# A change to a kernel

A Trainium2 kernel in raw Bass for eight cores. Each change is traced through the code before it is run; then its result is given, and at the end why.

## The inputs

From the reference program:

~~~python
kernel_name = 'mk_prb_d1_jaxref_1024_ba21f0'
def setup_inputs(seed: int = 0):
    np.random.seed(seed)
    _w = jnp.asarray
    def _L0_attn_setup():
        import jax, jax.numpy as jnp
        import numpy as np
        D_MODEL = 1024
        N_HEADS = 16
        HEAD_DIM = D_MODEL // N_HEADS
        ROPE_BASE = 10000.0
        def _rope_tables(T, dtype=jnp.float32):
            half = HEAD_DIM // 2
            inv_freq = 1.0 / ROPE_BASE ** (jnp.arange(0, HEAD_DIM, 2, dtype=jnp.float32) / HEAD_DIM)
            t = jnp.arange(T, dtype=jnp.float32)
            freqs = jnp.einsum('i,j->ij', t, inv_freq)
            return (jnp.cos(freqs).astype(dtype), jnp.sin(freqs).astype(dtype))
        def _apply_rotary(x, cos, sin):
            B, T, H, D = x.shape
            xr = x.reshape(B, T, H, D // 2, 2)
            x0, x1 = (xr[..., 0], xr[..., 1])
            c = cos[None, :, None, :]
            s = sin[None, :, None, :]
            out = jnp.stack([x0 * c - x1 * s, x0 * s + x1 * c], axis=-1)
            return out.reshape(B, T, H, D)
        key = jax.random.key(seed)
        ks = jax.random.split(key, 5)
        x = jax.random.normal(ks[0], (4, 1024, D_MODEL), dtype=jnp.float32)
        init = 1.0 / np.sqrt(D_MODEL)
        Wq = jax.random.uniform(ks[1], (D_MODEL, D_MODEL), jnp.float32, -init, init)
        Wk = jax.random.uniform(ks[2], (D_MODEL, D_MODEL), jnp.float32, -init, init)
        Wv = jax.random.uniform(ks[3], (D_MODEL, D_MODEL), jnp.float32, -init, init)
        Wo = jax.random.uniform(ks[4], (D_MODEL, D_MODEL), jnp.float32, -init, init)
        return {'x': x, 'Wq': Wq, 'Wk': Wk, 'Wv': Wv, 'Wo': Wo}
    _L0_attn_in = _L0_attn_setup()
    def _L0_ffn_setup():
        import jax, jax.numpy as jnp
        import numpy as np
        EMB_DIM = 1024
        HIDDEN = int(2 / 3 * 4 * EMB_DIM)
        NUM_EXPERTS = 8
        TOP_K = 2
        B, S = (4, 1024)
        key = jax.random.key(seed)
        ks = jax.random.split(key, 5)
        sc = 1.0 / np.sqrt(EMB_DIM)
        sh = 1.0 / np.sqrt(HIDDEN)
        return {'x': jax.random.normal(ks[0], (B, S, EMB_DIM), dtype=jnp.float32), 'Wg': jax.random.normal(ks[1], (NUM_EXPERTS, EMB_DIM), dtype=jnp.float32) * sc, 'W1': jax.random.normal(ks[2], (NUM_EXPERTS, HIDDEN, EMB_DIM), dtype=jnp.float32) * sc, 'W2': jax.random.normal(ks[3], (NUM_EXPERTS, HIDDEN, EMB_DIM), dtype=jnp.float32) * sc, 'W3': jax.random.normal(ks[4], (NUM_EXPERTS, EMB_DIM, HIDDEN), dtype=jnp.float32) * sh}
    _L0_ffn_in = _L0_ffn_setup()
    _d = {
        "L0_attn_x": _L0_attn_in["x"],
        "L0_attn_Wq": _L0_attn_in["Wq"],
        "L0_attn_Wk": _L0_attn_in["Wk"],
        "L0_attn_Wv": _L0_attn_in["Wv"],
        "L0_attn_Wo": _L0_attn_in["Wo"],
        "L0_ffn_Wg": _L0_ffn_in["Wg"],
        "L0_ffn_W1": _L0_ffn_in["W1"],
        "L0_ffn_W2": _L0_ffn_in["W2"],
        "L0_ffn_W3": _L0_ffn_in["W3"],
    }
    _x0 = _d["L0_attn_x"]
    _d["L0_attn_x"] = jax.random.normal(jax.random.fold_in(jax.random.key(seed), 1), (8, 2048, 1024), dtype=_x0.dtype)
    del _x0
    return _d
~~~

## The kernel

This version passes the check below. Parts that the changes do not touch are left out, as marked.

~~~python
import contextlib
import numpy as np
import concourse.bacc as bacc
import concourse.bass as bass
import concourse.mybir as mybir
from concourse.bass_utils import run_bass_kernel_spmd
F32 = mybir.dt.float32
BF16 = mybir.dt.bfloat16
I32 = mybir.dt.int32
AF = mybir.ActivationFunctionType
ALU = mybir.AluOpType
AX = mybir.AxisListType
T = 2048
D = 1024
KC = 8
NB = 16
NT = 4
NHP = 8
E = 8
HCH = 22
EPS = 1e-5
SCALE = 0.125
NBLK = 39
SLOTS = NBLK * 128
NPAIR = 20
NGRP = 5
HG = ((0, 6), (6, 12), (12, 17), (17, 22))
NQUAD = 10
NH = 8
NPT = 10
LAG = 2
# ... lines 32 to 39 stand in the diff
A_V = 98304
A_AO = 131584
A_W = 164352
A_PT = 180736
A_C1 = 190976
# ... lines 45 to 51 stand in the diff
A_W12 = (0, 112640)
A_W3 = ([145408 + c * 8192 for c in range(6)],
        [0, 8192, 16384, 24576, 112640, 120832])
A_SCR = 202752
A_HQ = (194560, 129024, 200704)
A_CMB = 145408
def n_ch(p):
    return (ORDER[p] + 4) // 4 if p < NB else 0
def groups_until(p, h):
    return sum(NH * n_ch(i) for i in range(p)) + h * n_ch(p)
def group_at(g):
    p = sum(groups_until(i, NH) <= g for i in range(NB))
    g -= groups_until(p, 0)
    return p, g // n_ch(p), g % n_ch(p)
def quad_blocks(q):
    return range(q * 4, min(q * 4 + 4, NBLK))
NPAIRS = HCH * NPAIR
NUNIT = 8 * NBLK
CH_HALF = sum(NH * n_ch(q) + 1 for q in range(NB))
GR_HALF = sum(NH * n_ch(q) for q in range(NB))
def build_nc():
    nc = bacc.Bacc("TRN2", target_bir_lowering=False)
    dt = nc.dram_tensor
    x_in = dt("x", [T, D], F32, kind="ExternalInput").ap()
    wqk_l = dt("wqk_l", [2, 128, 8192], F32, kind="ExternalInput").ap()
    wv_l = dt("wv_l", [128, 8192], F32, kind="ExternalInput").ap()
    wo_r = dt("wo_r", [NHP, 128, 1024], F32, kind="ExternalInput").ap()
    wg_r = dt("wg_r", [128, 64], F32, kind="ExternalInput").ap()
    w12_l = dt("w12_l", [HCH, KC, 128, 2048], F32, kind="ExternalInput").ap()
    w3_l = dt("w3_l", [2, HCH, 128, 4096], F32, kind="ExternalInput").ap()
# ... lines 82 to 86 left out
    out = dt("out", [T, D], F32, kind="ExternalOutput").ap()
    xg = dt("xg", [SLOTS, D], BF16).ap()
    hid_d = dt("hid_d", [HCH, 128, SLOTS], BF16).ap()
    y_d = [dt(f"y_d{h}", [SLOTS, 512], F32).ap() for h in range(2)]
    res_d = dt("res_d", [T, D], F32).ap()
    mr_d = dt("mr_d", [2 * NB, NH, 256], BF16).ap()
    w3_b = dt("w3_b", [2, HCH, 128, 4096], BF16).ap()
    with contextlib.ExitStack() as ctx:
# ... lines 95 to 97 left out
        def at(name, shape, dtype, off):
            return nc.alloc_sbuf_tensor_at(name, shape, dtype, offset=base + off)
        xn = at("xn", [128, KC * T], BF16, A_XN)
        xt = [at(f"xt{b}", [128, D], F32, A_QA + b * 4096) for b in range(NB)]
        xnr = at("xnr", [128, NB * D], BF16, A_AO)
        xnf = [at(f"xnf{i}", [128, D], F32, A_PT + i * 4096) for i in range(2)]
        zt = at("zt", [128, D], BF16, A_PT + 8192)
        rt = [at(f"rt{i}", [128, 136], F32, A_TMP + 6144 + i * 544) for i in range(12)]
        rcs = at("rcs", [128, 560], F32, A_TMP + 6144 + 6528)
        bns = at("bns", [128, NB * 12], F32, A_TMP + 6144 + 8768)
        lnst = at("lnst", [128, 128], F32, A_TMP + 6144 + 9536)
        wgr = at("wgr", [128, 64], F32, A_TMP + 6144 + 10048)
        cst = at("cst", [128, 512], F32, A_TMP)
        snt = at("snt", [128, 1024], F32, A_TMP + 2048)
        t1 = at("t1", [128, 1024], F32, A_TMP + 6144)
        t2 = at("t2", [128, 1024], F32, A_TMP + 10240)
        qkr = [at(f"qkr{i}", [128, 1024], BF16, A_TMP + 14336 + i * 2048) for i in range(2)]
        qa = at("qa", [128, NH * T], BF16, A_QA)
# ... lines 116 to 122 stand in the diff
        tri = at("tri_s", [128, 256], BF16, A_C1)
        i128f = at("i128f", [128, 128], F32, A_C1 + 512)
        cmx = at("cmx", [128, 128], F32, A_C1 + 1024)
        nm = at("nm", [128, 32], F32, A_C1 + 1536)
        rinv = at("rinv", [128, 8], F32, A_C1 + 1664)
        mrow = at("mrow", [8, 256], BF16, A_C1 + 1728)
        i128b = at("i128b", [128, 128], BF16, A_KEEP)
# ... lines 130 to 136 stand in the diff
        w12 = [[at(f"w12_{s}_{k}", [128, 2048], BF16, A_W12[s] + k * 4096) for k in range(KC)]
               for s in range(2)]
        sil = [at(f"sil{i}", [128, 256], F32, A_SCR + i * 1024) for i in range(2)]
        hid = [at(f"hid{i}", [128, 256], BF16, A_SCR + 2048 + i * 512) for i in range(4)]
        hst = [at(f"hst{i}", [128, 1024], BF16, A_SCR + 4096 + i * 2048) for i in range(2)]
        w3 = [[at(f"w3_{s}_{c}", [128, 4096], BF16, A_W3[s][c]) for c in range(6)]
              for s in range(2)]
        hq = [at(f"hq{i}", [128, 6 * 512], BF16, A_HQ[i]) for i in range(3)]
        yac = at("yac", [128, NBLK * 512], F32, A_XG)
        ya = [at(f"ya{i}", [128, 512], F32, 135168 + i * 2048) for i in range(2)]
        yb = [at(f"yb{i}", [128, 512], F32, 139264 + i * 2048) for i in range(2)]
        rb = [at(f"rb{i}", [128, 512], F32, (143360, 206848)[i]) for i in range(2)]
        ya2 = [at(f"yat{i}", [128, 512], F32, A_CMB + i * 2048) for i in range(8)]
        yb2 = [at(f"ybt{i}", [128, 512], F32, A_CMB + 16384 + i * 2048) for i in range(8)]
        rb2 = [at(f"rbt{i}", [128, 512], F32, A_CMB + 32768 + i * 2048) for i in range(8)]
        pp = en(nc.psum_tensor("pp", [128, 4096], F32))
        def sem(n):
            return en(nc.semaphore(n))
        c_i128f, c_tri, c_wgr, c_rc = sem("c_i128f"), sem("c_tri"), sem("c_wgr"), sem("c_rc")
# ... lines 156 to 164 stand in the diff
        d_w3 = (sem("d_w30"), sem("d_w31"))
        d_hq = [sem(f"d_hq{i}") for i in range(3)]
        d_y = sem("d_y")
        d_cv = [sem(f"d_cv{i}") for i in range(8)]
        d_g = (sem("d_g0"), sem("d_g1"))
        d_g2 = [sem(f"d_g2{i}") for i in range(8)]
        d_rb = (sem("d_rb0"), sem("d_rb1"))
        d_rb2 = [sem(f"d_rb2{i}") for i in range(8)]
        d_out = (sem("d_out0"), sem("d_out1"))
        d_out2 = [sem(f"d_out2{i}") for i in range(8)]
        g_zero, g_ones = sem("g_zero"), sem("g_ones")
        v_step = sem("v_step")
        v_var, v_xn, v_xnf = sem("v_var"), sem("v_xn"), sem("v_xnf")
        v_mask, v_dm, v_rt = sem("v_mask"), sem("v_dm"), sem("v_rt")
        a_sd, a_xnr, a_xn, a_e2 = sem("a_sd"), sem("a_xnr"), sem("a_xn"), sem("a_e2")
        p_xt, p_gate, p_rank = sem("p_xt"), sem("p_gate"), sem("p_rank")
        p_qk, p_qt, p_v, p_s1, p_s2, p_pv = (sem("p_qk"), sem("p_qt"), sem("p_v"), sem("p_s1"),
                                             sem("p_s2"), sem("p_pv"))
        v_rps, v_rp, v_mx, v_nm, v_ao = sem("v_rps"), sem("v_rp"), sem("v_mx"), sem("v_nm"), sem("v_ao")
        a_qt, a_v, a_ex, a_aot = sem("a_qt"), sem("a_v"), sem("a_ex"), sem("a_aot")
        p_aot, p_wo, v_wo = sem("p_aot"), sem("p_wo"), sem("v_wo")
        p_h, p_tp, a_sil, a_ev, v_hid = sem("p_h"), sem("p_tp"), sem("a_sil"), sem("a_ev"), sem("v_hid")
        p_y, v_y, v_cmb = sem("p_y"), sem("v_y"), sem("v_cmb")
        block = en(nc.Block())
        xn_kt = xn[:].rearrange("p (k t) -> p k t", k=KC)
        qa_ht = qa[:].rearrange("p (h t) -> p h t", h=NH)
        ka_ht = ka[:].rearrange("p (h t) -> p h t", h=NH)
        va_bh = va[:].rearrange("p (b h c) -> p b h c", b=NB, h=16)
        ao_bh = ao[:].rearrange("p (b h c) -> p b h c", b=NB, h=16)
        xgT_ks = xgT[:].rearrange("p (k t) -> p k t", k=KC)
        yac_jn = yac[:].rearrange("p (j n) -> p j n", j=NBLK)
        gate_ps = pp[:, 3584:3712]
# ... lines 197 to 202 stand in the diff
                    e.dma_start(xt[b][:], x_in[b * 128:(b + 1) * 128, :]).then_inc(d_x[g], 16)
                if g == 0:
                    e.dma_start(wgr[:], wg_r).then_inc(c_wgr, 16)
            e.dma_start(rcs[:], rc_in).then_inc(c_rc, 16)
            e.dma_start(cst[:], ct_in).then_inc(c_ct, 16)
            e.dma_start(snt[:], st_in).then_inc(c_st, 16)
            e.wait_ge(g_zero, 1)
            for j in range(NBLK):
                e.dma_start(xg[j * 128:(j + 1) * 128, :], zt[:]).then_inc(d_zero, 16)
            for half in range(2):
# ... lines 213 to 218 stand in the diff
                    e.wait_ge(d_mw, 16 * (half * NB + p + 1))
                    if half == 1 and p == 0:
                        e.wait_ge(d_qz, 16)
                    qb = ORDER[p]
                    e.dma_start(qa_ht[64:66, :, qb * 128:(qb + 1) * 128],
                                mr_d[half * NB + p].rearrange("h (r t) -> r h t", r=2)).then_inc(d_mr[p % 2], 16)
# ... lines 225 to 241 stand in the diff
                    w = min(1024, SLOTS - gi * 1024)
# ... lines 243 to 248 stand in the diff
                    e.wait_ge(d_cv[0], 16 * HG[0][1])
# ... lines 250 to 272 stand in the diff
                e.wait_ge(d_out2[i], 16 * 2)
        @block.gpsimd
        def _(e):
            e.memset(zt[:], 0.0).then_inc(g_zero, 1)
            e.dma_start(i128b[:], i128_in).then_inc(c_i128b, 16)
            e.dma_start(tri[:], tri_in).then_inc(c_tri, 16)
            for i in range(4):
                e.dma_start(wqk[:, i * 2048:(i + 1) * 2048],
                            wqk_l[0, :, i * 2048:(i + 1) * 2048]).then_inc(d_wqk, 16)
            e.wait_ge(v_xn, NB)
            e.wait_ge(a_xnr, NB)
            e.wait_ge(p_xt, NB)
            e.wait_ge(g_zero, 1)
            e.memset(qa[64:128, :].bitcast(F32), 0.0).then_inc(g_ones, 1)
            e.wait_ge(g_ones, 1)
            e.memset(ka[64:128, :].bitcast(F32), ONES2).then_inc(g_ones, 1)
            e.wait_ge(g_ones, 2)
# ... lines 290 to 304 stand in the diff
                e.dma_start(w3_b[h, c], w3_l[h, c]).then_inc(d_cv[h * 4 + gh], 16)
# ... lines 306 to 336 stand in the diff
                    e.wait_ge(p_h, NPAIR * (c - 1))
                for k in range(KC):
                    e.dma_start(w12[c % 2][k][:], w12_l[c, k]).then_inc(d_w12[c % 2], 16)
            e.wait_ge(d_y, 16 * NQUAD)
            e.wait_ge(a_ev, HCH * NGRP)
            for i in range(2):
                e.wait_ge(d_hst[i], 16 * HCH * NGRP // 2)
            for tb in range(NB):
                if tb >= 2:
                    e.wait_ge(d_out[tb % 2], 16 * (tb // 2))
                e.indirect_dma_start(ya[tb % 2][:], None, y_d[0][:, :], bass.IndirectOffsetOnAxis(
                    ap=slots[:, tb:tb + 1], axis=0)).then_inc(d_g[tb % 2], 16)
                e.indirect_dma_start(yb[tb % 2][:], None, y_d[0][:, :], bass.IndirectOffsetOnAxis(
                    ap=slots[:, NB + tb:NB + tb + 1], axis=0)).then_inc(d_g[tb % 2], 16)
            e.wait_ge(p_y, 7 * NBLK)
            e.wait_ge(d_y, 16 * 2 * NQUAD)
            for tb in range(NB):
                if tb >= 8:
# ... lines 355 to 360 left out
        def _(e):
            e.wait_ge(c_i128f, 16)
            e.wait_ge(c_wgr, 16)
            def gate(b):
                e.wait_ge(v_xnf, b + 1)
                for kc in range(KC):
                    r = e.matmul(pp[:, 3584 + b * 8:3592 + b * 8],
                                 xnf[b % 2][:, kc * 128:(kc + 1) * 128],
                                 wgr[:, kc * 8:(kc + 1) * 8], start=kc == 0, stop=kc == KC - 1)
                r.then_inc(p_gate, 1)
            for b in range(NB):
# ... lines 372 to 375 left out
                for kc in range(KC):
# ... lines 377 to 391 left out
            reg_e = [e.alloc_register(f"blk{i}") for i in range(NBLK)]
            e.wait_ge(a_xn, NB)
# ... lines 394 to 397 left out
            def head_transposes(half, b):
                m = half * NB + b
                e.wait_ge(v_rp, m + 1)
# ... lines 401 to 404 left out
                    r = e.transpose(tp[0:64, (i % 8) * 128:(i % 8 + 1) * 128],
                                    qkr[m % 2][:, i * 64:(i + 1) * 64], i128b[:])
                r.then_inc(p_qt, 1)
            def project_qk(half):
                e.wait_ge(d_wqk, 64 * (half + 1))
                for b in range(NB):
                    m = half * NB + b
                    if b >= 2:
                        e.wait_ge(v_rps, m - 1)
                    for n in range(2):
                        o = (m % 2) * 1024 + n * 512
                        for k in range(KC):
                            r = e.matmul(pp[:, o:o + 512],
                                         xn[:, k * T + b * 128:k * T + (b + 1) * 128],
                                         wqk[:, k * 1024 + n * 512:k * 1024 + (n + 1) * 512],
                                         start=k == 0, stop=k == KC - 1)
                    r.then_inc(p_qk, 1)
                    if b > 0:
# ... lines 423 to 429 stand in the diff
                    e.wait_ge(a_v, b - 1)
                for n in range(2):
                    o = (b % 2) * 1024 + n * 512
# ... lines 433 to 439 stand in the diff
                e.reg_load(reg_e[i], tab[0:1, i:i + 1])
            n1 = 0
            n2 = 0
            npv = 0
            e.wait_ge(g_ones, 3)
            e.wait_ge(a_v, NB)
            def scores(p, h, c):
                nonlocal n1
                q = ORDER[p]
                w = min(512, (q + 1) * 128 - c * 512)
                last = c == n_ch(p) - 1
                o = (n1 % 3) * 512
                if n1 >= 3:
                    e.wait_ge(v_mx, n1 - 2)
                r = e.matmul(pp[:, o:o + w], qa_ht[:, h, q * 128:(q + 1) * 128],
                             ka_ht[:, h, c * 512:c * 512 + w], start=True, stop=not last)
                if last:
# ... lines 457 to 524 left out
            e.wait_ge(d_wo, 16 * NHP)
            e.wait_ge(v_mx, 2 * CH_HALF)
            def rows_out(b):
                e.wait_ge(a_aot, b + 1)
                if b >= 2:
                    e.wait_ge(v_wo, 2 * (b - 1))
                for n in range(2):
                    o = (b % 2) * 1024 + n * 512
                    for hp in range(NHP):
                        r = e.matmul(pp[:, o:o + 512], aot[b % 2][:, hp * 128:(hp + 1) * 128],
                                     wo[hp][:, n * 512:(n + 1) * 512],
                                     start=hp == 0, stop=hp == NHP - 1)
                    r.then_inc(p_wo, 1)
            e.wait_ge(a_ex, 2 * GR_HALF)
            for b in range(NB):
                e.wait_ge(v_ao, 4 * NB)
                if b >= 2:
                    e.wait_ge(a_aot, b - 1)
                tp = pp[:, (4 + b % 2) * 512:(5 + b % 2) * 512].bitcast(BF16)
                for hp in range(NHP):
                    r = e.transpose(tp[:, hp * 128:(hp + 1) * 128],
                                    ao[:, b * D + hp * 128:b * D + (hp + 1) * 128], i128b[:])
                r.then_inc(p_aot, 1)
                if b > 0:
                    rows_out(b - 1)
# ... lines 550 to 556 stand in the diff
                if pi % 4 == 0 and g >= 2:
                    e.wait_ge(a_ev, g - 1)
                e.wait_ge(v_hid, n + 1)
                tp = pp[:, (4 + g % 2) * 512:(5 + g % 2) * 512].bitcast(BF16)
                for j in range(min(2, NBLK - pi * 2)):
                    o = (pi % 4) * 256 + j * 128
                    r = e.transpose(tp[:, o:o + 128], hid[n % 4][:, j * 128:(j + 1) * 128], i128b[:])
                r.then_inc(p_tp, 1)
            for n in range(NPAIRS):
                c, pi = n // NPAIR, n % NPAIR
                if pi == 0:
                    e.wait_ge(d_w12[c % 2], 16 * KC * (c // 2 + 1))
                if n >= 4:
# ... lines 570 to 575 stand in the diff
                    po = (n % 4) * 512 + j * 256
                    for k in range(KC):
                        r = e.matmul(pp[:, po:po + 256],
                                     xgT[:, k * SLOTS + i * 128:k * SLOTS + (i + 1) * 128],
                                     w12[c % 2][k][:, bass.ds(v, 256)],
                                     start=k == 0, stop=k == KC - 1)
                r.then_inc(p_h, 1)
                if n >= 2:
                    transposes(n - 2)
            transposes(NPAIRS - 2)
            transposes(NPAIRS - 1)
            e.wait_ge(a_ev, HCH * NGRP)
            e.wait_ge(v_hid, NPAIRS)
            for h in range(2):
                for gh, (c0, c1) in enumerate(HG):
                    s = h * 4 + gh
                    n_prev = sum(HG[t % 4][1] - HG[t % 4][0] for t in range(s % 2, s + 1, 2))
                    e.wait_ge(d_w3[s % 2], 16 * n_prev)
                    for q in range(NQUAD):
                        n_quad = s * NQUAD + q
                        e.wait_ge(d_hq[n_quad % 3], 16 * (n_quad // 3 + 1))
                        for i in quad_blocks(q):
                            u = s * NBLK + i
# ... lines 599 to 601 left out
                            for c in range(c1 - c0):
                                e.compute_val(v * 2 + (base + A_W3[s % 2][c]))
                            bank = u % 6
                            for c in range(c1 - c0):
                                ho = c * 512 + (i % 4) * 128
                                r = e.matmul(pp[:, bank * 512:(bank + 1) * 512],
                                             hq[n_quad % 3][:, ho:ho + 128],
                                             w3[s % 2][c][:, bass.ds(v, 512)],
                                             start=c == 0, stop=c == c1 - c0 - 1)
                            r.then_inc(p_y, 1)
        @block.scalar
        def _(e):
            def rows(b):
                e.wait_ge(v_xn, b + 1)
                e.copy(xnr[:, b * D:(b + 1) * D], xt[b][:]).then_inc(a_xnr, 1)
            def cols(b):
                e.wait_ge(v_xnf, b + 1)
                e.copy(xn_kt[:, :, b * 128:(b + 1) * 128],
                       xnf[b % 2][:].rearrange("p (k t) -> p k t", k=KC)).then_inc(a_xn, 1)
# ... lines 621 to 634 left out
            def head_evicts(half, b):
                m = half * NB + b
                e.wait_ge(p_qt, m + 1)
# ... lines 638 to 642 left out
            for half in range(2):
                if half == 1:
                    e.wait_ge(p_s2, GR_HALF)
                    e.wait_ge(p_s1, CH_HALF)
                for b in range(NB):
                    head_evicts(half, b)
                if half == 0:
                    for b in range(NB):
                        e.wait_ge(p_v, b + 1)
                        o = (b % 2) * 1024
                        e.copy(va_bh[:, b, :, 0:64],
                               pp[:, o:o + 1024].rearrange("p (h c) -> p h c", h=16)).then_inc(a_v, 1)
                for p in range(NB):
                    for h in range(NH):
                        for c in range(n_ch(p)):
                            w = min(512, (ORDER[p] + 1) * 128 - c * 512)
                            e.wait_ge(p_s2, n2 + 1)
                            if n2 >= NPT:
                                e.wait_ge(p_pv, n2 - NPT + 1)
# ... lines 662 to 673 stand in the diff
                if g >= 2:
                    e.wait_ge(d_hst[g % 2], 16 * (g // 2))
                tp = pp[:, (4 + g % 2) * 512:(5 + g % 2) * 512].bitcast(BF16)
                e.copy(hst[g % 2][:, 0:w], tp[:, 0:w]).then_inc(a_ev, 1)
            e.wait_ge(v_wo, 2 * NB)
            for n in range(NPAIRS):
                w = min(2, NBLK - (n % NPAIR) * 2)
                e.wait_ge(p_h, n + 1)
                if n >= 2:
                    e.wait_ge(v_hid, n - 1)
                hv = pp[:, (n % 4) * 512:(n % 4) * 512 + 512].rearrange("p (j s) -> p j s", j=2)
                e.activation(sil[n % 2][:].rearrange("p (j s) -> p j s", j=2)[:, 0:w, :],
                             hv[:, 0:w, 0:128], AF.Silu).then_inc(a_sil, 1)
                if n % 4 == 1 and n >= 5:
                    evict(n // 4 - 1)
            evict(HCH * NGRP - 1)
            def store_y(h, q):
                blks = quad_blocks(q)
                e.wait_ge(v_y, (h * 4 + 3) * NBLK + blks[-1] + 1)
# ... lines 693 to 729 stand in the diff
            for q in range(NQUAD):
                store_y(1, q)
            for tb in range(NB):
                e.wait_ge(v_cmb, NB + tb + 1)
                e.dma_start(out[tb * 128:(tb + 1) * 128, 512:1024], ya2[tb % 8][:]).then_inc(d_out2[tb % 8], 16)
                if tb < 8:
                    e.dma_start(rb2[tb][:], res_d[(tb + 8) * 128:(tb + 9) * 128, 512:1024]
                                ).then_inc(d_rb2[tb], 16)
        @block.vector
        def _(e):
            n_step = 0
            def step(r):
                nonlocal n_step
                n_step += 1
                r.then_inc(v_step, 1)
                e.wait_ge(v_step, n_step)
            mv = lnst[:, 0:32].rearrange("p (b s) -> p b s", s=2)
            def stats(g):
# ... lines 748 to 765 left out
            def gather_cols(b):
                e.wait_ge(p_xt, b + 1)
                if b >= 2:
                    e.wait_ge(p_gate, b - 1)
                    e.wait_ge(a_xn, b - 1)
# ... lines 771 to 788 left out
            e.wait_ge(p_gate, NB)
# ... lines 790 to 824 left out
            for ex in range(1, E):
                step(e.scalar_tensor_tensor(gt[:, 0:NBLK], rcs[0:1, 256:256 + NBLK], st8[0:1, 16 + ex:17 + ex],
                                            gt[:, 0:NBLK], ALU.is_ge, ALU.add))
            e.tensor_scalar(tab[0:1, 0:NBLK], gt[:, 0:NBLK], 256.0, None, ALU.mult).then_inc(v_rt, 1)
# ... lines 829 to 835 left out
            e.wait_ge(a_xn, NB)
            def rope(half):
                for b in range(NB):
# ... lines 839 to 844 left out
                    e.wait_ge(p_qk, m + 1)
# ... lines 846 to 852 left out
                    if m >= 2:
                        e.wait_ge(p_qt, m - 1)
                    e.tensor_tensor(qkr[m % 2][:], t1[:], t2[:], ALU.add).then_inc(v_rp, 1)
                    e.wait_ge(v_rp, m + 1)
# ... lines 857 to 873 left out
                e.wait_ge(p_s1, n1 + 1)
                if half * NB + p >= 1:
                    e.wait_ge(d_mw, 16 * (half * NB + p))
                step(e.tensor_copy(mrow[0:8, 0:128], pp[0:8, o:o + 128]))
                e.tensor_tensor(mrow[0:8, 128:256], pp[0:8, o:o + 128], mrow[0:8, 0:128],
                                ALU.subtract).then_inc(v_mx, 1)
                n1 += 1
            def attended(half, p, s):
                u = (half * NB + p) * 2 + s
                e.wait_ge(p_pv, half * GR_HALF + groups_until(p, s * 4 + 4))
                o = (6 + u % 2) * 512
                ps = pp[:, o:o + 260].rearrange("p (h c) -> p h c", h=4)
                ri = rinv[:, (u % 2) * 4:(u % 2) * 4 + 4]
                if u >= 2:
                    e.wait_ge(v_ao, u - 1)
                step(e.reciprocal(ri, ps[:, :, 64]))
                e.tensor_tensor(ao_bh[:, ORDER[p], half * 8 + s * 4:half * 8 + s * 4 + 4, :], ps[:, :, 0:64],
                                ri.unsqueeze(2).to_broadcast([128, 4, 64]),
# ... lines 892 to 897 stand in the diff
                        if p < NB:
                            maxima(p, h)
                        if h == 0 and 0 < p <= NB:
                            max_rows(half, p - 1)
                        if h == 2 and i > 0:
                            attended(half, i - 1, 1)
                        if h == 6 and i >= 0:
                            attended(half, i, 0)
                    if p < NB:
# ... lines 907 to 913 stand in the diff
                    k = b * 2 + n
# ... lines 915 to 921 stand in the diff
                e.wait_ge(a_sil, n + 1)
                if n >= 4:
                    e.wait_ge(p_tp, n - 3)
                hv = pp[:, (n % 4) * 512:(n % 4) * 512 + 512].rearrange("p (j s) -> p j s", j=2)
                e.tensor_tensor(hid[n % 4][:].rearrange("p (j s) -> p j s", j=2)[:, 0:w, :],
                                sil[n % 2][:].rearrange("p (j s) -> p j s", j=2)[:, 0:w, :],
                                hv[:, 0:w, 128:256], ALU.mult).then_inc(v_hid, 1)
            def combine(tb):
                p = tb % 2
                e.wait_ge(d_rb[p], 16 * (tb // 2 + 1))
                e.wait_ge(d_g[p], 32 * (tb // 2 + 1))
                step(e.scalar_tensor_tensor(ya[p][:], ya[p][:], gts[:, tb:tb + 1], rb[p][:],
                                            ALU.mult, ALU.add))
                e.scalar_tensor_tensor(ya[p][:], yb[p][:], gts[:, 16 + tb:17 + tb], ya[p][:],
                                       ALU.mult, ALU.add).then_inc(v_cmb, 1)
            n_cmb = 0
            for s in range(8):
                for i in range(NBLK):
                    u = s * NBLK + i
                    bank = u % 6
                    yj = yac[:, i * 512:(i + 1) * 512]
                    e.wait_ge(p_y, u + 1)
                    if s == 4:
                        e.wait_ge(d_y, 16 * NQUAD)
                    if s % 4 == 0:
                        e.tensor_copy(yj, pp[:, bank * 512:(bank + 1) * 512]).then_inc(v_y, 1)
                    else:
                        e.wait_ge(v_y, u - NBLK + 1)
# ... lines 950 to 954 left out
            for tb in range(NB):
# ... lines 956 to 960 left out
                e.scalar_tensor_tensor(ya2[p][:], yb2[p][:], gts[:, 16 + tb:17 + tb], ya2[p][:],
                                       ALU.mult, ALU.add).then_inc(v_cmb, 1)
# ... lines 963 to 967 left out
def kernel(L0_attn_x, L0_attn_Wq, L0_attn_Wk, L0_attn_Wv, L0_attn_Wo,
# ... lines 969 to 981 left out
    wv_l = _moving(Wv)
    wo_r = np.ascontiguousarray(Wo.T.reshape(8, 128, 1024))
    wg_r = np.ascontiguousarray(Wg.reshape(8, 8, 128).transpose(2, 1, 0).reshape(128, 64))
    HPAD = HCH * 128
    W1p = np.zeros((E, HPAD, D), np.float32)
    W1p[:, :2730] = W1
    W2p = np.zeros((E, HPAD, D), np.float32)
    W2p[:, :2730] = W2
    W3p = np.zeros((E, D, HPAD), np.float32)
    W3p[:, :, :2730] = W3
    w12 = np.stack([W1p, W2p], 0).reshape(2, E, HCH, 128, 8, 128)
    w12_l = np.ascontiguousarray(w12.transpose(2, 4, 5, 1, 0, 3)).reshape(HCH, 8, 128, 2048)
    w3_l = np.ascontiguousarray(
        W3p.reshape(E, 2, 512, HCH, 128).transpose(1, 3, 4, 0, 2)).reshape(2, HCH, 128, 4096)
# ... lines 996 to 1012 left out
    rc[:, 256:256 + NBLK] = np.arange(NBLK)[None, :]
    rc[:, 304:432] = np.triu(np.ones((128, 128)), 1)
    rc[:, 432:560] = 1.0
    shared = {
        "wqk_l": wqk_l, "wv_l": wv_l, "wo_r": wo_r, "wg_r": wg_r,
        "w12_l": w12_l, "w3_l": w3_l,
# ... lines 1019 to 1024 left out
~~~

## The check

Each version is built for the chip and then run in the instruction-level simulator with its race detector on. The run must end, and the outputs must be finite and agree with the reference within bounds. A version can fail by a data race, a semaphore race, a deadlock, NaN or inf, wrong values, a read of memory that it has not written, or a refusal by the build. The simulator fills memory that was never written with NaN and refuses most reads of bytes that still belong to an earlier tile.

## Change 1, to the kernel above

~~~diff
--- before.py
+++ after.py
@@ -32,8 +32,10 @@
 ONES2 = float(np.array([0x3F803F80], np.uint32).view(np.float32)[0])
 AHEAD = 3
 ORDER = (1, 3, 6, 9, 12, 15, 14, 13, 11, 10, 8, 7, 5, 4, 2, 0)
-NC_EARLY = 12
-NC_HALF = (0, 0, 1, 1, 1, 2, 1, 2, 1, 1, 1, 1, 1, 1, 0, 0)
+NC_EARLY = 8
+NC_MID = 9
+NC_HALF = ((0, 0, 1, 1, 1, 2, 1, 2, 1, 2, 1, 1, 1, 1, 0, 0),
+           (0, 0, 0, 0, 0, 2, 1, 2, 2, 1, 1, 1, 1, 1, 0, 0))
 A_XN = 0
 A_QA = 32768
 A_KA = 65536
@@ -45,7 +47,7 @@
 A_TMP = 193536
 A_KEEP = 211968
 A_END = 212800
-A_XW = 180736
+A_XW = (201216, 205312, 180736, 184832)
 A_RES = 188928
 A_AOT = 197120
 A_XG = 32768
@@ -116,7 +118,8 @@
         ka = at("ka", [128, NH * T], BF16, A_KA)
         va = at("va", [128, NB * 16 * 65], BF16, A_V)
         ao = at("ao", [128, NB * D], BF16, A_AO)
-        wv = at("wv", [128, 8192], BF16, A_AO)
+        wv = [at(f"wv{k}", [128, 1024], BF16, A_PT + k * 2048 if k < 5 else A_AO + (k - 5) * 2048)
+              for k in range(KC)]
         wqk = at("wqk", [128, 8192], BF16, A_W)
         wo = [at(f"wo{i}", [128, D], BF16, A_W + i * 2048) for i in range(NHP)]
         pt = [at(f"pt{i}", [128, 512], BF16, A_PT + i * 1024) for i in range(NPT)]
@@ -130,7 +133,7 @@
         gts = at("gts", [128, 64], F32, A_KEEP + 256)
         slots = at("slots", [128, 32], I32, A_KEEP + 512)
         tab = at("tab", [128, 40], I32, A_KEEP + 640)
-        xw = [at(f"xw{i}", [128, D], F32, A_XW + i * 4096) for i in range(2)]
+        xw = [at(f"xw{i}", [128, D], F32, A_XW[i]) for i in range(4)]
         rs = [at(f"rs{i}", [128, D], F32, A_RES + i * 4096) for i in range(2)]
         aot = [at(f"aot{i}", [128, D], BF16, A_AOT + i * 2048) for i in range(2)]
         xgT = at("xgT", [128, KC * SLOTS], BF16, A_XG)
@@ -156,9 +159,10 @@
         c_ct, c_st, c_i128b = sem("c_ct"), sem("c_st"), sem("c_i128b")
         d_x = [sem(f"d_x{g}") for g in range(4)]
         d_wqk, d_wv = sem("d_wqk"), sem("d_wv")
-        d_wo, d_zero, d_scat, d_xgT = sem("d_wo"), sem("d_zero"), sem("d_scat"), sem("d_xgT")
+        d_wo, d_zero, d_scat = sem("d_wo"), sem("d_zero"), sem("d_scat")
+        d_xgT = [sem(f"d_xgT{r}") for r in range(8)]
         d_mr, d_mw, d_qz = (sem("d_mr0"), sem("d_mr1")), sem("d_mw"), sem("d_qz")
-        d_xw = (sem("d_xw0"), sem("d_xw1"))
+        d_xw = [sem(f"d_xw{i}") for i in range(4)]
         d_res = (sem("d_res0"), sem("d_res1"))
         d_w12 = (sem("d_w120"), sem("d_w121"))
         d_hst = (sem("d_hst0"), sem("d_hst1"))
@@ -197,6 +201,14 @@
         rank_ps = pp[:, 3840:3976]
         @block.sync
         def _(e):
+            def load_hq(n_quad):
+                c0, c1 = HG[n_quad // NQUAD % 4]
+                q = n_quad % NQUAD
+                w = len(quad_blocks(q)) * 128
+                hv = hq[n_quad % 3][:].rearrange("p (c t) -> p c t", c=6)
+                e.dma_start(hv[:, 0:c1 - c0, 0:w],
+                            hid_d[c0:c1, :, q * 512:q * 512 + w].rearrange("c p t -> p c t")
+                            ).then_inc(d_hq[n_quad % 3], 16)
             e.dma_start(i128f[:], i128_in).then_inc(c_i128f, 16)
             for g in range(4):
                 for b in range(g * 4, g * 4 + 4):
@@ -213,6 +225,10 @@
                 if half == 1:
                     e.wait_ge(p_s2, GR_HALF)
                     e.dma_start(qa[64:66, :], qa[66:68, :]).then_inc(d_qz, 16)
+                    e.wait_ge(p_qt, 2 * NB)
+                    e.wait_ge(v_rp, 2 * NB)
+                    for b in range(2):
+                        e.dma_start(xw[b][:], x_in[b * 128:(b + 1) * 128, :]).then_inc(d_xw[b], 16)
                 for p in range(NB):
                     e.wait_ge(v_mx, half * CH_HALF + groups_until(p, NH) + n_ch(p + 1) + p + 1)
                     e.dma_start(mr_d[half * NB + p], mrow[:]).then_inc(d_mw, 16)
@@ -225,17 +241,11 @@
             e.wait_ge(p_pv, 2 * GR_HALF)
             e.wait_ge(d_scat, 16 * 2 * NB)
             e.wait_ge(v_ao, 4 * NB)
-            for b in range(2):
+            for b in range(2, 4):
                 e.dma_start(xw[b][:], x_in[b * 128:(b + 1) * 128, :]).then_inc(d_xw[b], 16)
             for r in range(8):
                 e.dma_start_transpose(xgT_ks[:, :, r * 624:(r + 1) * 624],
-                                      xg[r * 624:(r + 1) * 624, :]).then_inc(d_xgT, 16)
-            for b in range(NB):
-                e.wait_ge(v_wo, 2 * (b + 1))
-                e.dma_start(res_d[b * 128:(b + 1) * 128, :], rs[b % 2][:]).then_inc(d_res[b % 2], 16)
-                if b + 2 < NB:
-                    e.dma_start(xw[b % 2][:],
-                                x_in[(b + 2) * 128:(b + 3) * 128, :]).then_inc(d_xw[b % 2], 16)
+                                      xg[r * 624:(r + 1) * 624, :]).then_inc(d_xgT[r], 16)
             for c in range(HCH):
                 for gi in range(NGRP):
                     g = c * NGRP + gi
@@ -243,6 +253,15 @@
                     e.wait_ge(a_ev, g + 1)
                     e.dma_start(hid_d[c, :, gi * 1024:gi * 1024 + w],
                                 hst[g % 2][:, 0:w]).then_inc(d_hst[g % 2], 16)
+                if c == 10:
+                    for i in range(2):
+                        e.wait_ge(d_hst[i], 16 * (((c + 1) * NGRP + 1 - i) // 2))
+                    load_hq(0)
+                if c == HCH - 2:
+                    e.wait_ge(p_h, NPAIR * (HCH - 1))
+                    e.wait_ge(d_cv[1], 16 * (HG[1][1] - HG[1][0]))
+                    for cc in range(4):
+                        e.dma_start(w3[1][cc][:], w3_b[0, HG[1][0] + cc]).then_inc(d_w3[1], 16)
                 if c == 2:
                     e.wait_ge(d_res[0], 16 * NB // 2)
                     e.wait_ge(d_res[1], 16 * NB // 2)
@@ -250,23 +269,17 @@
                     for cc in range(HG[0][1]):
                         e.dma_start(w3[0][cc][:], w3_b[0, cc]).then_inc(d_w3[0], 16)
             e.wait_ge(p_h, NPAIRS)
-            e.wait_ge(d_hst[0], 16 * HCH * NGRP // 2)
-            e.wait_ge(d_hst[1], 16 * HCH * NGRP // 2)
-            e.wait_ge(d_xgT, 16 * 8)
-            n_quad = 0
-            for h in range(2):
-                for c0, c1 in HG:
-                    for q in range(NQUAD):
-                        w = len(quad_blocks(q)) * 128
-                        ring = n_quad % 3
-                        if n_quad >= 3:
-                            po = n_quad - 3
-                            e.wait_ge(p_y, (po // NQUAD) * NBLK + min((po % NQUAD) * 4 + 4, NBLK))
-                        hv = hq[ring][:].rearrange("p (c t) -> p c t", c=6)
-                        e.dma_start(hv[:, 0:c1 - c0, 0:w],
-                                    hid_d[c0:c1, :, q * 512:q * 512 + w].rearrange("c p t -> p c t")
-                                    ).then_inc(d_hq[ring], 16)
-                        n_quad += 1
+            e.wait_ge(p_tp, NPAIRS)
+            for r in range(8):
+                e.wait_ge(d_xgT[r], 16)
+            for n_quad in range(1, 8 * NQUAD):
+                if n_quad == 3 * NQUAD:
+                    e.wait_ge(d_hst[0], 16 * HCH * NGRP // 2)
+                    e.wait_ge(d_hst[1], 16 * HCH * NGRP // 2)
+                if n_quad >= 3:
+                    po = n_quad - 3
+                    e.wait_ge(p_y, (po // NQUAD) * NBLK + min((po % NQUAD) * 4 + 4, NBLK))
+                load_hq(n_quad)
             for i in range(2):
                 e.wait_ge(d_out[i], 16 * 8)
             for i in range(8):
@@ -290,15 +303,17 @@
             e.memset(va_bh[:, :, :, 64], 1.0).then_inc(g_ones, 1)
             e.wait_ge(v_rt, 1)
             e.wait_ge(d_zero, 16 * NBLK)
+            e.wait_ge(p_gate, NB)
+            e.wait_ge(a_xn, NB)
             for b in range(NB):
                 for k in range(2):
                     e.indirect_dma_start(
                         xg[:, :], bass.IndirectOffsetOnAxis(ap=slots[:, k * NB + b:k * NB + b + 1], axis=0),
                         xnr[:, b * D:(b + 1) * D], None).then_inc(d_scat, 16)
-            e.wait_ge(d_scat, 16 * 2 * NB)
-            for i in range(4):
-                e.dma_start(wv[:, i * 2048:(i + 1) * 2048],
-                            wv_l[:, i * 2048:(i + 1) * 2048]).then_inc(d_wv, 16)
+                e.wait_ge(d_scat, 16 * 2 * (b + 1))
+                if b == 2:
+                    for k in range(KC):
+                        e.dma_start(wv[k][:], wv_l[:, k * 1024:(k + 1) * 1024]).then_inc(d_wv, 16)
             def cast_w3(m):
                 h, c = m // HCH, m % HCH
                 gh = sum(c >= c1 for _, c1 in HG)
@@ -306,31 +321,33 @@
             m = 0
             for half in range(2):
                 if half == 0:
-                    for _ in range(NC_EARLY):
-                        cast_w3(m)
-                        m += 1
                     e.wait_ge(p_qk, NB)
                     for i in range(4):
                         e.dma_start(wqk[:, i * 2048:(i + 1) * 2048],
                                     wqk_l[1, :, i * 2048:(i + 1) * 2048]).then_inc(d_wqk, 16)
+                    for _ in range(NC_EARLY):
+                        cast_w3(m)
+                        m += 1
                 else:
                     e.wait_ge(p_s2, GR_HALF)
-                    for _ in range(2 * HCH - NC_EARLY - 2 * sum(NC_HALF)):
+                    for _ in range(NC_MID):
                         cast_w3(m)
                         m += 1
+                    e.wait_ge(p_qk, 2 * NB)
+                    e.wait_ge(p_v, NB)
                 for p in range(NB):
-                    if NC_HALF[p] > 0:
+                    if half == 1 or NC_HALF[half][p] > 0:
                         pm = min(p + 2, NB - 1)
                         e.wait_ge(d_mr[pm % 2], 16 * (half * NB // 2 + pm // 2 + 1))
-                    for _ in range(NC_HALF[p]):
+                    if half == 1 and p == 2:
+                        for i in range(NHP):
+                            e.dma_start(wo[i][:], wo_r[i]).then_inc(d_wo, 16)
+                    if half == 1 and p in (3, 4):
+                        for k in range((p - 3) * 4, (p - 2) * 4):
+                            e.dma_start(w12[0][k][:], w12_l[0, k]).then_inc(d_w12[0], 16)
+                    for _ in range(NC_HALF[half][p]):
                         cast_w3(m)
                         m += 1
-            e.wait_ge(p_qk, 2 * NB)
-            e.wait_ge(p_v, NB)
-            for i in range(NHP):
-                e.dma_start(wo[i][:], wo_r[i]).then_inc(d_wo, 16)
-            for k in range(KC):
-                e.dma_start(w12[0][k][:], w12_l[0, k]).then_inc(d_w12[0], 16)
             e.wait_ge(p_wo, 2 * NB)
             for c in range(1, HCH):
                 if c >= 2:
@@ -423,7 +440,7 @@
                         head_transposes(half, b - 1)
                 head_transposes(half, NB - 1)
             project_qk(0)
-            e.wait_ge(d_wv, 64)
+            e.wait_ge(d_wv, 16 * KC)
             e.wait_ge(v_rps, NB)
             for b in range(NB):
                 if b >= 2:
@@ -433,7 +450,7 @@
                     for k in range(KC):
                         r = e.matmul(pp[:, o:o + 512],
                                      xn[:, k * T + b * 128:k * T + (b + 1) * 128],
-                                     wv[:, k * 1024 + n * 512:k * 1024 + (n + 1) * 512],
+                                     wv[k][:, n * 512:(n + 1) * 512],
                                      start=k == 0, stop=k == KC - 1)
                 r.then_inc(p_v, 1)
             for i in range(NBLK):
@@ -550,7 +567,6 @@
             rows_out(NB - 1)
             e.wait_ge(v_wo, 2 * NB)
             e.wait_ge(a_aot, NB)
-            e.wait_ge(d_xgT, 16 * 8)
             def transposes(n):
                 c, pi = n // NPAIR, n % NPAIR
                 g = n // 4
@@ -570,6 +586,8 @@
                     e.wait_ge(v_hid, n - 3)
                 for j in range(min(2, NBLK - pi * 2)):
                     i = pi * 2 + j
+                    if c == 0:
+                        e.wait_ge(d_xgT[((i + 1) * 128 - 1) // 624], 16)
                     v = e.snap(reg_e[i], min_val=0, max_val=1792)
                     for k in range(KC):
                         e.compute_val(v * 2 + (base + A_W12[c % 2] + k * 4096))
@@ -662,12 +680,21 @@
                             o = (3 + n2 % 3) * 512
                             e.activation(pt[n2 % NPT][:, 0:w], pp[:, o:o + w], AF.Exp).then_inc(a_ex, 1)
                             n2 += 1
+            def rows_done(b):
+                e.wait_ge(v_wo, 2 * (b + 1))
+                e.dma_start(res_d[b * 128:(b + 1) * 128, :], rs[b % 2][:]).then_inc(d_res[b % 2], 16)
+                if b + 4 < NB:
+                    e.dma_start(xw[b % 4][:],
+                                x_in[(b + 4) * 128:(b + 5) * 128, :]).then_inc(d_xw[b % 4], 16)
             for b in range(NB):
                 e.wait_ge(p_aot, b + 1)
                 if b >= 2:
                     e.wait_ge(p_wo, 2 * (b - 1))
                 tp = pp[:, (4 + b % 2) * 512:(5 + b % 2) * 512].bitcast(BF16)
                 e.copy(aot[b % 2][:], tp).then_inc(a_aot, 1)
+                if b > 0:
+                    rows_done(b - 1)
+            rows_done(NB - 1)
             def evict(g):
                 w = min(1024, SLOTS - (g % NGRP) * 1024)
                 e.wait_ge(p_tp, g * 4 + 4)
@@ -693,37 +720,39 @@
                 e.dma_start(y_d[h][blks[0] * 128:(blks[-1] + 1) * 128, :]
                             .rearrange("(j p) n -> p j n", p=128),
                             yac_jn[:, blks[0]:blks[-1] + 1, :]).then_inc(d_y, 16)
-            def load_w3(i):
+            def load_w3(i, cc):
                 h, (c0, c1) = i // 4, HG[i % 4]
-                e.wait_ge(d_cv[i], 16 * (c1 - c0))
-                for cc in range(c0, c1):
-                    e.dma_start(w3[i % 2][cc - c0][:], w3_b[h, cc]).then_inc(d_w3[i % 2], 16)
+                if cc < c1 - c0:
+                    e.wait_ge(d_cv[i], 16 * (c1 - c0))
+                    e.dma_start(w3[i % 2][cc][:], w3_b[h, c0 + cc]).then_inc(d_w3[i % 2], 16)
+            def res_half(tb):
+                e.dma_start(rb[tb % 2][:], res_d[tb * 128:(tb + 1) * 128, 0:512]).then_inc(d_rb[tb % 2], 16)
+            def out_half(tb):
+                e.wait_ge(v_cmb, tb + 1)
+                e.dma_start(out[tb * 128:(tb + 1) * 128, 0:512], ya[tb % 2][:]).then_inc(d_out[tb % 2], 16)
             e.wait_ge(p_h, NPAIRS)
+            for cc in range(4, 6):
+                load_w3(1, cc)
             e.wait_ge(a_ev, HCH * NGRP)
             for i in range(2):
                 e.wait_ge(d_hst[i], 16 * HCH * NGRP // 2)
-            load_w3(1)
-            for i in range(2, 5):
-                e.wait_ge(p_y, (i - 1) * NBLK)
-                load_w3(i)
-            for q in range(NQUAD):
-                store_y(0, q)
-            e.wait_ge(p_y, 4 * NBLK)
-            load_w3(5)
-            for tb in range(NB):
-                if tb == 8:
-                    e.wait_ge(p_y, 5 * NBLK)
-                    load_w3(6)
-                if tb >= 2:
-                    e.wait_ge(v_cmb, tb - 1)
-                    e.dma_start(out[(tb - 2) * 128:(tb - 1) * 128, 0:512],
-                                ya[tb % 2][:]).then_inc(d_out[tb % 2], 16)
-                e.dma_start(rb[tb % 2][:], res_d[tb * 128:(tb + 1) * 128, 0:512]).then_inc(d_rb[tb % 2], 16)
-            for tb in (14, 15):
-                e.wait_ge(v_cmb, tb + 1)
-                e.dma_start(out[tb * 128:(tb + 1) * 128, 0:512], ya[tb % 2][:]).then_inc(d_out[tb % 2], 16)
-            e.wait_ge(p_y, 6 * NBLK)
-            load_w3(7)
+            for s in range(1, 7):
+                if s in (4, 5):
+                    for tb in (0, 1) if s == 4 else ():
+                        res_half(tb)
+                for i in range(NBLK):
+                    if i % 5 == 0 and i <= 25:
+                        e.wait_ge(p_y, s * NBLK + i)
+                        load_w3(s + 1, i // 5)
+                    if s == 3 and i % 4 == 3:
+                        store_y(0, i // 4)
+                    if s in (4, 5) and i >= 13 and (i - 13) * 2 % 7 < 2:
+                        tb = (s - 4) * 8 + (i - 13) * 2 // 7
+                        out_half(tb)
+                        if tb + 2 < NB:
+                            res_half(tb + 2)
+                if s == 3:
+                    store_y(0, NQUAD - 1)
             e.wait_ge(p_y, 7 * NBLK)
             for tb in range(8):
                 e.dma_start(rb2[tb][:], res_d[tb * 128:(tb + 1) * 128, 512:1024]).then_inc(d_rb2[tb], 16)
@@ -892,6 +921,7 @@
                                 ALU.mult).then_inc(v_ao, 1)
             for half in range(2):
                 rope(half)
+                e.wait_ge(d_scat, 16 * 2 * NB)
                 for i in range(-AHEAD, NB):
                     p = i + AHEAD
                     for h in range(NH):
@@ -907,7 +937,7 @@
                         neg_max(p)
                 attended(half, NB - 1, 1)
             for b in range(NB):
-                e.wait_ge(d_xw[b % 2], 16 * (b // 2 + 1))
+                e.wait_ge(d_xw[b % 4], 16 * (b // 4 + 1))
                 if b >= 2:
                     e.wait_ge(d_res[b % 2], 16 * (b // 2))
                 for n in range(2):
@@ -915,7 +945,7 @@
                     o = (b % 2) * 1024 + n * 512
                     e.wait_ge(p_wo, k + 1)
                     e.tensor_tensor(rs[b % 2][:, n * 512:(n + 1) * 512],
-                                    xw[b % 2][:, n * 512:(n + 1) * 512],
+                                    xw[b % 4][:, n * 512:(n + 1) * 512],
                                     pp[:, o:o + 512], ALU.add).then_inc(v_wo, 1)
             for n in range(NPAIRS):
                 w = min(2, NBLK - (n % NPAIR) * 2)
~~~

### Trace

1. The diff, hunk by hunk.
   - Constants: `NC_EARLY`, `NC_MID`, `NC_HALF` set the cast counts. `A_XW` gives four slots.
   - `wv` becomes 8 tiles over A_PT and A_AO; `xw` grows to 4. `d_xgT` has 8 semaphores, `d_xw` 4.
   - Sync: `load_hq`; early xw 0/1 loads in half 1; res stores leave; `load_hq(0)` at c=10; four w3[1] loads at c=20; shorter waits before the quads.
   - Gpsimd: scatter with a wait per block, wv inside it; casts moved; wo and w12[0] in half 1.
   - PE: `d_wv` 16*KC; `d_xgT[r]` per block in c=0.
   - Scalar: `rows_done`; w3 loads, y stores and outputs interleaved.
   - Vector: a `d_scat` wait after rope; xw modulo 4.

2. Cast totals. `NC_HALF[0]` sums to 15 and `NC_HALF[1]` to 12; 8+15+9+12 = 44 = 2*HCH. Each `d_cv` gets 6, 6, 5, 5, and waiters ask for the full group. The count holds.

3. wv placement. Tiles 0..4 fill 180736..190976, which held xnf (8192 bytes) and zt (2048). Are those readers done? Before the scatter gpsimd waits `d_zero` 16*NBLK (zt), `p_gate` NB and `a_xn` NB (both xnf readers). Tiles 5..7 cover A_AO..A_AO+6144, exactly xnr blocks 0, 1, 2. They are loaded at b==2, after `d_scat` reaches 96, the full count of six scatters. F32 to BF16 on gpsimd is legal: the Trainium skill's DMA page ties casting to SWDGE. Eight loads give 128 = 16*KC, what PE awaits. Closed.

4. Who now orders ao writes behind the scatters of blocks 3..15? The old wait came through wv. Vector's new `e.wait_ge(d_scat, 16 * 2 * NB)` precedes every `attended`. pt writes follow ACT's own `p_v` waits, so wv 0..4 has been read; ao writes follow `p_pv`, later in PE's order than V. Could the new vector wait cycle? The scatters need `v_rt`, `p_gate`, `a_xn`, `d_zero`, all earlier than rope(0). No cycle.

5. xw 0/1 at 201216..209408 cover t1, t2 and qkr0. Sync waits `v_rp` 32 and `p_qt` 32, so rope(1) has consumed t1 and t2 and PE has read qkr. aot ends at 201216. Those two semaphores need rope(1), PE transposes and ACT evictions, none needing a half-1 mr transfer, so sync does not block itself. xw 2/3 lie in pt and wait `p_pv` 2*GR_HALF.

6. Row loop. `rows_done(b)` waits `v_wo` 2(b+1), stores rs, reloads xw[b%4]. Block 4 awaits `d_xw[0]` 32, issued in rows_done(0); block 15 awaits `d_xw[3]` 64. Is there a cycle? ACT calls rows_done(b-1) after copy b. It needs rows_out(b-1), which needs `a_aot` b, already given. Vector for block b-1 needs rs of b-3, issued one ACT iteration earlier. At b=15, copy 15 precedes rows_done(14), then rows_done(15). Progress holds.

7. wo and w12[0] in half 1. wo equals the wqk region, and w12[0] (0..32768) equals xn. Gpsimd waits `p_qk` 32 and `p_v` 16 before the loop, which covers every reader. At p=0 the `d_mr[0]` threshold is 16*(8+1+1)=160, the increment of pair row 2; at p=15 pm=15 gives 256 on `d_mr[1]`. Both are reachable without gpsimd. w12[0] totals 128.

8. xgT waits. Block 4 spans columns 512..639, slices 0 and 1, yet waits only for slice 1. The skill's DMA page says completion is not FIFO, so does slice 0 remain unwaited? Block 0 waited `d_xgT[0]` on the same engine. The step of 128 is under 624, so every slice 0..7 is visited in order, up to 4991//624 = 7. Transposes stay on one stream, SP.

9. `load_hq(0)` at c=10: 55 groups, even 28 and odd 27, match (56//2, 55//2). hq0 at 194560..200704 covered rs1, aot and snt; sync waited both `d_res` at c=2, which follows all `v_wo` and so all `p_wo`.

10. Quads 1..29 read hid_d rows through c=16 before the full `d_hst` wait at quad 30. Rows 11..16 have no direct sync wait. Sync did wait `a_ev` 110; evict(109) waited `d_hst[1]` 864 and evict(108) `d_hst[0]` 864, so groups through 107 landed, all of c≤20. HG[3] starts at quad 30, after the full wait. hq1 needs w12[1] free (`p_h` NPAIRS); hq2 needs sil and hid free, given by `p_tp` NPAIRS.

11. w3[1] tiles 0..3 take 0..32768, the w12[0] region, whose last user is c=20; sync waits `p_h` 420. Tiles 4, 5 in w12[1] wait for NPAIRS on ACT. Six increments in all: 96, what PE awaits at s=1. For s=1..6, tile cc of group s+1 follows `p_y` ≥ s*39, so the previous user of that slot has finished; cc=5 is skipped for five-tile groups.

12. y stores: at s=3, i=3 → q=0 … i=35 → q=8, then q=9; ten in all. PE's s=3 needs group 3, loaded during s=2, so the `v_y` waits can be met. res_d reads follow sync's `d_res`, then `d_w3[0]`, PE and `p_y`, which orders them after ACT's stores.

13. Outputs: i-13 = 0, 4, 7, 11, 14, 18, 21, 25 give tb 0..7 at s=4, 8..15 at s=5. `out_half` waits `v_cmb`. If the combine calls ran later than this, ACT would hold back group s+1 at i≥15 and stall PE. The lines that place combine are left out (950 to 954). The old ACT order shows only that six combines fit before group 6 is loaded and all sixteen before group 7. Printed lines show no cycle, and each rb refill follows the preceding output.

14. Weighing. No race, short count or overwritten tile was found. The riskiest new access is the hid_d read of rows 11..16 without a direct store wait, closed by `e.wait_ge(d_hst[g % 2], 16 * (g // 2))` through `a_ev`. The remaining doubt is the unseen combine schedule, a possible hang. The forecast is a pass.

Verdict before the run: it passes the check (chance of passing: 79 in 100).

### Result

The version passed the check. It also gave the right result on a Trainium2 chip.

## Why change 1 passed

A near version failed with a data race:

~~~text
RaceCondition: Single-core race (core 0)
WRITE(ao_95) without proper synchronization with prior op READ(xnr_66) that updates d_scat to 128, but this WRITE only waited on d_scat >= 96. The prior op is SDMA packets on SWDGE queue 0 (qPoolDynamic) engines 0,1,2,3,4,5,6,7,8,9,10,11,12,13,14,15 (#21 on engine 0).
Prior Instruction I-896 :  PL DMACopy out=[dt.bfloat16@xg_set:[[1024, 4992], [1, 1024]]] in=[dt.bfloat16@xnr_66_set+3072:[[16384, 128], [1, 1024]], dt.int32@slots_131_set+19:[[32, 128], [1, 1]], R[Pool_last_index_894]] queue=qPoolDynamic mode=Copy oob_is_err=True cce_op=AluOpType.bypass single_packet=False ant_dge_precooked=False  update:S[d_scat]+=16
[cut]
~~~

From that version to this one:

~~~diff
--- before.py
+++ after.py
@@ -922,4 +922,5 @@
             for half in range(2):
                 rope(half)
+                e.wait_ge(d_scat, 16 * 2 * NB)
                 for i in range(-AHEAD, NB):
                     p = i + AHEAD
~~~

The near version breaks in the shared region at `A_AO`. The scatters read `xnr` there, and attention later writes `ao` over it.

The kernel before the change was protected by `e.wait_ge(d_scat, 16 * 2 * NB)` ahead of the `wv` loads. Every V product, and so every `ao` write, came after all 32 scatters. Now the loads start at `b == 2`, after `e.wait_ge(d_scat, 16 * 2 * (b + 1))`, which is 96. Through `d_wv`, PE and `p_pv` the `ao` write inherits only that 96.

Vector's own `e.wait_ge(d_scat, 16 * 2 * NB)` after `rope(half)` restores 512 before any `attended`. The near version lacks that line alone. Its message names a `WRITE(ao_95)` that "only waited on d_scat >= 96" against the scatter reading `xnr` at +3072 with `slots` +19. That is block 3, k=1, the eighth scatter, which brings `d_scat` to 128. The writing instruction is cut; it is likely the write for `ORDER[1]`, which is 3.

The deciding rule comes from the message and the code: a write over a scatter's source must be ordered behind that scatter; here Vector's wait on `d_scat` for all 32 does it. The DMA skill page agrees that a completion semaphore is the available ordering.

The trace in hindsight. Step 4 decided it: it asked who orders `ao` behind the scatters of blocks 3..15 and named the line whose removal produced the near version's race. Step 6 slips on one detail: `rows_done(b - 3)` runs in ACT iteration b-2, so the store of `rs` for block b-3 is issued two iterations earlier, not one; its conclusion stands. The sums recount: 44 casts, `d_mr` 160 and 256, `d_hst` 28 and 27 groups, 864 for the last two evictions, and the `tb` positions 0 to 25.

Step 14 called the `hid_d` rows the riskiest access; the near run shows the `ao` order breaking once its line is gone, while removal of the `hid_d` wait was not run.

Step 13 rested on the left-out combine placement. The pass in the simulator and the right result on the chip settle that these runs did not hang there.

To carry over. When a full semaphore wait is split so that a load can start early, list every later writer that inherited the full count through that load, and check that each still waits for all the DMAs reading its bytes.
